# A change to a kernel

A Trainium2 kernel in raw Bass. Each change is traced through the code before it is run; then its result is given, and at the end why.

## The inputs

From the reference program:

~~~python
kernel_name = 'mk_early_fusion_d1_tok_img768_r4_62c36d'
~~~

The reference program's inputs, by name, type and shape:

~~~text
x: float32 [4, 32, 128, 128]
txt: float32 [4, 128, 192]
L0_tok_conv_w: float32 [128, 32, 8, 8]
L0_tok_conv_b: float32 [128]
L0_tok_ln1_g: float32 [2, 128]
L0_tok_ln1_b: float32 [2, 128]
L0_tok_qkv_w: float32 [2, 128, 1536]
L0_tok_out_w: float32 [2, 512, 128]
L0_tok_out_b: float32 [2, 128]
L0_tok_ln2_g: float32 [2, 128]
L0_tok_ln2_b: float32 [2, 128]
L0_tok_ff1_w: float32 [2, 128, 512]
L0_tok_ff1_b: float32 [2, 512]
L0_tok_ff2_w: float32 [2, 512, 128]
L0_tok_ff2_b: float32 [2, 128]
L0_tok_lnf_g: float32 [128]
L0_tok_lnf_b: float32 [128]
L0_tok_head_w: float32 [128, 192]
L0_tok_head_b: float32 [192]
L0_attn_g: float32 [512, 512]
L0_attn_attention_mask: float32 [1, 512]
L0_attn_Wq: float32 [192, 192]
L0_attn_bq: float32 [192]
L0_attn_Wv: float32 [192, 192]
L0_attn_bv: float32 [192]
L0_ffn_norm_scale: float32 [192]
L0_ffn_gate_w: float32 [16, 192]
L0_ffn_gate_b: float32 [16]
L0_ffn_mlp1_w: float32 [16, 768, 192]
L0_ffn_mlp1_b: float32 [16, 768]
L0_ffn_mlp2_w: float32 [16, 192, 384]
L0_ffn_mlp2_b: float32 [16, 192]
~~~

## The kernel

This version passes the check below. Parts that the changes do not touch are left out, as marked.

~~~python
import concourse.bass as bass
from concourse import mybir
from contextlib import ExitStack
import math
P = 128
NB, NPIX, D, KT = 4, 256, 128, 16
NT_IMG = NB * NPIX // P
LAYERS, INNER, HD, MLP = 2, 512, 64, 512
NPAIR = INNER // P
C, NH, DH = 192, 12, 16
NT = 12
KEYB = 12
QS = 1536
CB = C - P
# ... lines 15 to 19 left out
E, TOPK, FF = 16, 4, 384
# ... lines 21 to 23 left out
MT = (TOPK * QS - E) // P + E
# ... lines 25 to 28 left out
NW = 4
# ... lines 30 to 56 left out
def fusion_kernel(nc, patches, conv_w, cols, rows, qkv_w, out_w, ff1_w, ff2_w, head_w, txt,
# ... lines 58 to 61 left out
    with ctx:
        def sb(name, shape, dt=f32):
            return ctx.enter_context(nc.sbuf_tensor(name, shape, dt))
        def sem(name):
            return ctx.enter_context(nc.semaphore(name))
# ... lines 67 to 89 left out
        v_perm = carve(NT * C).rearrange("p (t c) -> p t c", t=NT)
# ... lines 91 to 97 left out
        b1_rows = carve(P)[0:E * 6]
# ... lines 99 to 128 left out
        b2_sb = mid[0:E, 8560:8560 + C]
# ... lines 130 to 136 left out
        sig = [mid[:, 2432 + i * FF:2816 + i * FF] for i in range(2)]
        prod = [mid[:, 3200 + i * FF:3584 + i * FF] for i in range(2)]
        actv = [mid[:, 3968 + i * FF:4352 + i * FF] for i in range(2)]
        yt = [mid[:, 5504 + i * C:5696 + i * C] for i in range(NW)]
        v_dram = nc.dram_tensor("v_dram", (QS, C), f32, kind="Internal").ap()
# ... lines 142 to 145 left out
        qv = sb("qv", [P, NT, 2 * C])
# ... lines 147 to 150 left out
        ones16 = sb("ones16", [P, P], f16)
# ... lines 152 to 157 left out
        bucket0 = sb("bucket0", [P, E])
# ... lines 159 to 165 left out
        cnt, tiles_e, ends = [qn[:, 16 * i:16 * i + 16] for i in range(3)]
# ... lines 167 to 190 left out
        mask = sb("mask", [P, E], f16)
        seen = sb("seen", [P, E], f16)
        slot_e = sb("slot_e", [P, E])
# ... lines 194 to 202 left out
        patch_in = [None, None] + [sem(f"patch_in{b}") for b in range(2, NB)]
# ... lines 204 to 209 left out
        acc_ready, acc_taken = sem("acc_ready"), sem("acc_taken")
        act_ready, act_taken = sem("act_ready"), sem("act_taken")
# ... lines 212 to 221 left out
        stack_ready, stack_in, tr_ready, tr_taken = sem("stack_ready"), sem("stack_in"), sem("tr_ready"), sem("tr_taken")
        vhead_ready = sem("vhead_ready")
        v_out, v_in = sem("v_out"), sem("v_in")
# ... lines 225 to 229 left out
        t_ready, mask_ready, slots_ready = sem("t_ready"), sem("mask_ready"), sem("slots_ready")
        rows_out = [sem("rows_out0"), sem("rows_out1")]
        base_ready = sem("base_ready")
        plan_cols_ready, plan_ready = sem("plan_cols_ready"), sem("plan_ready")
# ... lines 234 to 240 stand in the diff
        prod_ready, actv_ready = sem("prod_ready"), sem("actv_ready")
        y_psum, y_sb = sem("y_psum"), sem("y_sb")
        y_ready2, y_out = sem("y_ready2"), [sem("y_out0"), sem("y_out1")]
        zero_sums, sums_joined = sem("zero_sums"), sem("sums_joined")
        gd_ready, wexp_ready, token_ready = sem("gd_ready"), sem("wexp_ready"), sem("token_ready")
        combT_psum, combT_ready = sem("combT_psum"), sem("combT_ready")
# ... lines 247 to 269 left out
        def _(sp):
            for k in range(0, KT, KT // 4):
                ks = slice(k, k + KT // 4)
                sp.dma_start(convw_sb[:, ks, :], conv_w[:, ks, :]).then_inc(convw_in[k * 4 // KT], 16)
                sp.dma_start(patch_sb[0][:, ks, :], patches[0][:, ks, :]).then_inc(patch0_in[k * 4 // KT], 16)
            sp.dma_start(rows_sb, rows[:, 0:5 * D].broadcast_to([P, 5 * D])).then_inc(rows_in, 16)
            for k in range(0, KT, KT // 4):
                ks = slice(k, k + KT // 4)
                sp.dma_start(patch_sb[1][:, ks, :], patches[1][:, ks, :]).then_inc(patch1_in[k * 4 // KT], 16)
            for dst, src, s in ((cols_sb[:], cols, cols_in), (qkvw_sb, qkv_w, qkvw_in),
# ... lines 280 to 283 left out
                sp.dma_start(dst, src).then_inc(s, 16)
            for dst, src in ((wqva_sb, wqv_a), (wqvb_sb, wqv_b), (gatea_sb[:], gate_a), (gateb_sb[:], gate_b),
                             (nscale_sb[:], nscale.broadcast_to([P, C]))):
                sp.dma_start(dst, src).then_inc(small_in, 16)
            for b in range(NB):
                sp.dma_start(h_res[:, 3 * b + 2, :], txt[b]).then_inc(small_in, 16)
            sp.wait_ge(pool_step, 1)
            sp.dma_start(xs[SPARE:SPARE + NSPARE * P, :].rearrange("(t p) c -> p t c", p=P),
                         zero_rows[:].unsqueeze(1).broadcast_to([P, NSPARE, RW])).then_inc(spare_zero, 16)
            sp.dma_start(odd_sum.rearrange("(t p) c -> p t c", p=P),
                         zero_rows[:, 0:C].unsqueeze(1).broadcast_to([P, NT + 1, C])).then_inc(zero_sums, 16)
            sp.wait_ge(spare_zero, 16)
# ... lines 296 to 329 stand in the diff
            narrow = w1_b[0:CB, :].rearrange("p (e c) -> p e c", e=E)
            pieces = [(w2_sb[:, k * (E // 2) * 3 * C:(k + 1) * (E // 2) * 3 * C],
                       w2[:, k * (E // 2) * 3 * C:(k + 1) * (E // 2) * 3 * C], w_in) for k in range(2)]
            pieces += [(cat[:, e:e + 4, 0:768], wide[:, e:e + 4, :], w1_joined) for e in range(0, E, 4)]
            pieces += [(cat[HROW * half:HROW * half + CB, :, 768:W1C], narrow[:, :, half * FF:(half + 1) * FF], w1_joined)
                       for half in range(2)]
            sp.wait_ge(acc_taken, TOK_ACC)
            sp.wait_ge(act_taken, TOK_ACT)
            for n in range(1, NT):
                stacks(n, n % 2)
                if 2 <= n < 2 + len(pieces):
                    dst, src, s = pieces[n - 2]
                    sp.dma_start(dst, src).then_inc(s, 16)
            sp.wait_ge(w1_joined, 16 * 6)
            sp.wait_ge(plan_ready, 1)
            def load_weights(j, q):
                if not isinstance(j, int) or j >= NW:
                    sp.wait_ge(h_done, j * 2 - (2 * NW - 2))
                row = sp.value_load(exrow_i[0:1, bass.ds(j, 1)], min_val=0, max_val=(E - 1) * P)
                sp.dma_start(w1_tile[q], w1_cat[bass.ds(row, P), :]).then_inc(w1_in[q], 16)
            def load_rows(j, q):
                if not isinstance(j, int) or j >= NW:
                    sp.wait_ge(x_read, j - (NW - 1))
                    sp.wait_ge(x_copied, j - (NW - 1))
                row = sp.value_load(row_i[0:1, bass.ds(j, 1)], min_val=0, max_val=SPARE + (NSPARE - 1) * P)
                sp.dma_start(xt[q], xs[bass.ds(row, P), :]).then_inc(x_in[q], 16)
# ... lines 356 to 365 stand in the diff
                    load_weights(i * NW + q, q)
# ... lines 367 to 372 stand in the diff
            nc.gpsimd.memset(ident[:], 0.0).then_inc(consts_ready, 1)
            nc.gpsimd.memset(ones[:], 1.0).then_inc(consts_ready, 1)
            nc.gpsimd.memset(ones16[:], 1.0).then_inc(consts_ready, 1)
# ... lines 376 to 378 left out
            nc.gpsimd.affine_select(out=tri[:], in_=ones16[:], compare_op=ALU.is_gt, fill=0.0, base=0,
# ... lines 380 to 384 left out
            nc.gpsimd.memset(seen[:], 0.0).then_inc(consts_ready, 1)
            nc.gpsimd.memset(euler[:], math.e).then_inc(consts_ready, 1)
            for dst, pat, per_partition in ((iota_e, [[1, E]], 0), (bucket0, [[BUCKET, E]], 0), (token_no, [[P, NT]], 1)):
                nc.gpsimd.iota(dst[:], pattern=pat, base=0, channel_multiplier=per_partition,
                               allow_small_or_imprecise_dtypes=True).then_inc(consts_ready, 1)
            for i, dst in enumerate((*hnT[0], tT)):
                pool.wait_ge(consts_ready, NCONST - 3 + i)
                nc.gpsimd.memset(dst[CB:CB + 1, P:2 * P], 1.0).then_inc(consts_ready, 1)
            pool.wait_ge(consts_ready, NCONST)
            step(nc.gpsimd.iota(zero_rows[:, TOKEN:RW].bitcast(u32), pattern=[[0, 1]], base=DUMP, channel_multiplier=1))
            for k in range(2):
                pool.dma_start(out[DUMP + k * CB:DUMP + (k + 1) * CB, :],
                               zero_rows[k * CB:(k + 1) * CB, 0:C]).then_inc(rows_out[k], 16)
# ... lines 398 to 404 left out
            def norm_root(n):
                pool.wait_ge(ss_ready, n + 1)
                nc.gpsimd.tensor_tensor(nrm[:], ss[:], phalf[:, 0:NH], ALU.pow).then_inc(nrm_ready, 1)
            norms, qs, jobs = 0, 0, 0
            for stage, l, b, tiles in schedule():
# ... lines 410 to 412 left out
                if stage == "PT" and tiles[0] == 2:
                    pool.wait_ge(acc_taken, ctx_jobs)
# ... lines 415 to 419 left out
                    for i, t in enumerate(hnT[1]):
                        pool.wait_ge(consts_ready, NCONST + 5 + i)
                        nc.gpsimd.memset(t[CB:CB + 1, P:2 * P], 1.0).then_inc(consts_ready, 1)
# ... lines 423 to 427 left out
                if stage == "T" and l < LAYERS:
# ... lines 429 to 432 left out
                    nc.gpsimd.tensor_tensor(x, x, rows_sb[:, off:off + D].unsqueeze(1).broadcast_to([P, 2, D]),
                                            ALU.add).then_inc(xbias_ready, 1)
                if stage == "Q":
                    for t in (2 * b, 2 * b + 1):
# ... lines 437 to 439 left out
                        nc.gpsimd.tensor_tensor(v, v, qrec[:, t, :].unsqueeze(2).broadcast_to([P, 8, HD]),
                                                ALU.mult).then_inc(qnorm_ready, 1)
# ... lines 442 to 445 left out
            pool.wait_ge(acc_taken, TOK_ACC)
            pool.wait_ge(act_taken, TOK_ACT)
# ... lines 448 to 450 left out
            def head_v(n, r):
                nc.gpsimd.tensor_copy(vhead[r][:, :, 0:DH], v_perm[:, :, bass.ds(n * DH, DH)]).then_inc(vhead_ready, 1)
            def route(r):
# ... lines 454 to 463 stand in the diff
            def base_add(r):
                hr = h_res[:, bass.ds(r, 1), :].rearrange("p a c -> p (a c)")
                nc.gpsimd.tensor_tensor(hr, hr, ln[:], ALU.add).then_inc(base_ready, 1)
# ... lines 467 to 475 stand in the diff
            def pool_head(n, par, old=True, prep2=True):
                pool.wait_ge(oacc_ready, n)
                head_v(n + 1, 1 - par)
                if old:
                    weights(n - 2)
# ... lines 481 to 487 stand in the diff
            pool.wait_ge(v_in, 16 * NB)
            head_v(0, 0)
            pool.wait_ge(buckets_zero, 16 * E)
# ... lines 491 to 494 left out
            with pool.Fori(0, 4) as i:
# ... lines 496 to 499 left out
            step.rebase(before + 8 * POOL_STEPS)
            pool_head(NT - 2, 0, prep2=False)
            nc.gpsimd.iota(edges, pattern=[[P, NT]], base=0, channel_multiplier=0,
# ... lines 503 to 516 stand in the diff
                if before is not None:
                    pool.wait_ge(y_out[r], before)
                pool.wait_ge(sig_ready, j + 1)
                pool.wait_ge(prod_ready, j + 1)
                if not isinstance(j, int) or j >= 2:
                    pool.wait_ge(y_psum, j - 1)
                nc.gpsimd.tensor_tensor(actv[r], prod[r], sig[r], ALU.mult).then_inc(actv_ready, 1)
            def add_rows(j, q, before):
                r = q % 2
                if before is not None:
                    pool.wait_ge(y_out[r], before)
                held_wait(pool, y_ready2, j + 1)
                nc.gpsimd.indirect_dma_start(
                    sums[r], bass.IndirectOffsetOnAxis(ap=tok_idx[q], axis=0), yt[q], None,
                    compute_op=ALU.add).then_inc(y_out[r], 16)
            expert(0, 0)
            expert(1, 1)
            expert(2, 0)
            pool.wait_ge(out_init, 16)
            add_rows(0, 0, None)
            expert(3, 1)
            pool.wait_ge(zero_sums, 16)
            add_rows(1, 1, None)
            expert(4, 0)
# ... lines 541 to 551 stand in the diff
            pool.wait_ge(y_out[1], 16 * (MT // 2))
# ... lines 553 to 559 stand in the diff
            def acc_job():
                if acc[0] >= 2:
                    pe.wait_ge(acc_taken, acc[0] - 1)
                acc[0] += 1
                return bank((acc[0] - 1) % 2)
            def act_job():
                if acts[0] >= 2:
                    pe.wait_ge(act_taken, acts[0] - 1)
                acts[0] += 1
                return bank(2 + (acts[0] - 1) % 2)
            b7 = bank(7)
# ... lines 571 to 574 left out
            for stage, l, b, tiles in schedule():
                mine = (2 * b, 2 * b + 1) if b is not None else ()
# ... lines 577 to 602 left out
                if stage == "A":
                    if b == 0 and l == 0:
                        pe.wait_ge(qkvw_in, 16)
                    pe.wait_ge(act_taken, t_job[b])
# ... lines 607 to 648 left out
                if stage == "W":
                    pe.wait_ge(tokw_in, 16 * 4)
                    pe.wait_ge(acc_taken, ctx_job[b])
# ... lines 652 to 660 left out
                if stage == "K":
                    pe.wait_ge(trk_taken, trk_of[b])
                    pe.wait_ge(act_taken, v_job[b])
# ... lines 664 to 679 left out
                if stage == "D1":
                    pe.wait_ge(act_taken, t_job[b])
# ... lines 682 to 689 left out
                if stage == "D2":
                    pe.wait_ge(act_taken, hid_job[b])
# ... lines 692 to 697 left out
                if stage == "H":
                    pe.wait_ge(act_taken, t_job[b])
# ... lines 700 to 702 left out
                if stage == "PT":
                    pe.wait_ge(y_ready, norm_of[tiles])
# ... lines 705 to 712 left out
                if stage == "PP":
                    pe.wait_ge(small_in, 16 * 9)
                    pe.wait_ge(consts_ready, NCONST + 7)
                    pe.wait_ge(act_taken, pt_of[tiles])
                    for s in range(2):
                        o, h = act_job()[:, 0:2 * C], hnT[half_of[tiles]][s]
                        nc.tensor.matmul(o, h[:, 0:P], wqva_sb, start=True, stop=False)
                        nc.tensor.matmul(o, h[0:CB + 1, P:2 * P], wqvb_sb, start=False, stop=True).then_inc(act_ready, 1)
# ... lines 721 to 734 left out
            def weighted(n, par, kb):
# ... lines 736 to 739 left out
                for g in range(QG):
                    last = nc.tensor.matmul(oacc[32 * g:32 * g + 32, 0:QW], vhead[par][:, kb, :],
# ... lines 742 to 744 left out
            def out_transpose(r, job):
                pe.wait_ge(tr_taken, job)
                pe.wait_ge(oacc_ready, r + 1)
                for c in range(3):
                    last = nc.tensor.transpose(b7[:, c * P:(c + 1) * P], o_acc[:, c * P:(c + 1) * P], ident[:])
                last.then_inc(tr_ready, 1)
            def t_transpose(r, par, job):
                pe.wait_ge(tr_taken, job)
                pe.wait_ge(t_ready, r + 1)
                nc.tensor.transpose(b7[:, 0:P], t_row[par][:, 0:P], ident[:])
                nc.tensor.transpose(b7[0:CB, P:2 * P], t_row[par][:, P:C], ident[:]).then_inc(tr_ready, 1)
            def logits(job):
# ... lines 757 to 771 stand in the diff
                def ahead(kb):
                    if kb < KEYB:
                        scores(par, kb, n * KEYB + (kb - 1))
                    elif not last:
                        scores(1 - par, kb - KEYB, n * KEYB + (kb - 1))
                for kb in range(0, KEYB, 2):
# ... lines 778 to 782 left out
                    elif last:
                        if kb == 0: t_transpose(n - 2, par, base)
                        if kb == 2: logits(base + 2)
                        if kb == 8: t_transpose(n - 1, 1 - par, base + 4)
# ... lines 787 to 789 left out
                    else:
                        if kb == 0: t_transpose(n - 2, par, base)
# ... lines 792 to 801 left out
            pe.wait_ge(acc_taken, TOK_ACC)
            pe.wait_ge(act_taken, TOK_ACT)
# ... lines 804 to 806 left out
            pe.wait_ge(b1_in, 16)
            pe.wait_ge(trk_taken, trks)
            pe.wait_ge(ctxw_taken, ctxws)
            nc.tensor.transpose(b7[:, 0:E * 6], b1_rows, ident[0:E * 6, 0:E * 6]).then_inc(tr_ready, 1)
            pe_head(0, 0)
            pe_head(1, 1, old=False)
            with pe.Fori(0, 4) as i:
# ... lines 814 to 822 left out
            ranks(NT - 2, base)
            def weighted_bias(pair):
                for s in range(2):
                    t = 2 * pair + s
                    last = nc.tensor.matmul(bank(BIAS_BANK[pair])[:, s * C:s * C + C], combT[:, t * P:(t + 1) * P], b2_sb,
                                            start=True, stop=True)
                last.then_inc(bias_psum, 1)
            pe.wait_ge(combT_ready, 1)
            pe.wait_ge(b2_in, 16)
            weighted_bias(0)
# ... lines 833 to 856 stand in the diff
                o = bank(7 * (q % 2))
                nc.tensor.transpose(o[:, 0:P], xt[q][:, 0:P], ident[:])
                nc.tensor.transpose(o[:, P:2 * P], xt[q][:, P:2 * P], ident[:]).then_inc(x_read, 1)
            def mlp1(j, q, n_loaded, narrow_first=False):
                r = q % 2
                pe.wait_ge(xT_ready, j + 1)
                pe.wait_ge(w1_in[q], n_loaded)
                if not isinstance(j, int) or j >= 2:
                    pe.wait_ge(lin_ready, j - 1)
                banks = [bank(1 + 2 * half + r) for half in range(2)]
                def wide(begins, ends):
                    for half in range(2):
                        for c in range(3):
                            last = nc.tensor.matmul(banks[half][:, c * P:(c + 1) * P],
                                                    w1_t[q][:, half * FF + c * P:half * FF + (c + 1) * P], xtT[r][:, 0:P],
                                                    start=begins and c == 0, stop=ends and c == 2)
                        if ends:
                            last.then_inc(h_done, 1)
                def narrow(begins, ends):
                    for c in range(3):
                        for half in range(2):
                            rows_ = slice(HROW * half, HROW * half + CB)
                            last = nc.tensor.matmul(banks[half][:, c * P:(c + 1) * P], w1_h[q][rows_, c * P:(c + 1) * P],
                                                    xtT[r][rows_, P:2 * P], start=begins and c == 0, stop=ends and c == 2,
                                                    tile_position=(HROW * half, 0))
                            if ends and c == 2:
                                last.then_inc(h_done, 1)
                if narrow_first:
                    narrow(True, False)
                    wide(False, True)
                else:
                    wide(True, False)
                    narrow(False, True)
            def mlp2(j, r):
                ex = pe.value_load(ej_i[0:1, bass.ds(j, 1)], min_val=0, max_val=E - 1)
                pe.wait_ge(actv_ready, j + 1)
                if not isinstance(j, int) or j >= 2:
                    pe.wait_ge(y_sb, j - 1)
                for c in range(3):
                    last = nc.tensor.matmul(bank(5 + r)[:, 0:C], actv[r][:, c * P:(c + 1) * P],
                                            w2_sb[:, bass.ds((ex * 3 + c) * C, C)], start=(c == 0), stop=(c == 2))
                last.then_inc(y_psum, 1)
            def two_tiles(j, q, loaded):
                mlp1(j, q, loaded + 16)
                mlp1(j + 1, q + 1, loaded + 16, narrow_first=True)
                x_transpose(j + 2, (q + 2) % NW, loaded + 16 * ((q + 2) // NW + 1))
# ... lines 903 to 910 stand in the diff
            with pe.Fori(1, MT // NW) as i:
                for q in (0, 2):
                    two_tiles(i * NW + q, q, i * 16)
                    mlp2(i * NW + (q - 2), 0)
                    mlp2(i * NW + (q - 1), 1)
            two_tiles(MT - 3, 0, MT // NW * 16)
            mlp2(MT - 5, 0)
            mlp1(MT - 1, 2, MT // NW * 16 + 16)
            for j in range(MT - 4, MT):
                mlp2(j, j % 2)
        @block.scalar
        def _(act):
            acts = [0]
            def act_job():
                acts[0] += 1
                act.wait_ge(act_ready, acts[0])
                return bank(2 + (acts[0] - 1) % 2)
            act.wait_ge(cols_in, 16)
            kts, trks, acc, pts, half = 0, 0, 0, 0, {}
            for stage, l, b, tiles in schedule():
                if stage == "T":
                    i = half.get(b, 0)
# ... lines 933 to 935 left out
                    nc.scalar.activation(yT[:, b * NPIX:(b + 1) * NPIX], src[:, 0:NPIX], ACT.Identity,
                                         bias=cols_sb[:, o:o + 1], scale=cols_sb[:, g:g + 1]).then_inc(act_taken, 1)
                if stage == "A":
# ... lines 939 to 946 left out
                    for t in (2 * b, 2 * b + 1):
                        src = act_job()
                        nc.scalar.activation(v_tok[t], src, ACT.Identity).then_inc(act_taken, 1)
                    for s in range(2):
                        act.wait_ge(acc_taken, acc + s + 1)
# ... lines 952 to 957 left out
                if stage == "D1":
                    for hp in range(2):
# ... lines 960 to 964 left out
                        last.then_inc(act_taken, 1)
                if stage == "PT":
# ... lines 967 to 970 left out
                    nc.scalar.activation(both[0:CB, :, P:2 * P], src[0:CB, :, P:2 * P], ACT.Identity).then_inc(act_taken, 1)
                if stage == "PP":
                    for t in tiles:
                        src = act_job()
                        nc.scalar.activation(qv[:, t, :], src[:, 0:2 * C], ACT.Identity).then_inc(act_taken, 1)
# ... lines 976 to 992 left out
            for i, cols_ in enumerate((slice(0, (NT - 2) * P), slice((NT - 2) * P, NT * P))):
                act.wait_ge(combT_psum, i + 1)
                nc.scalar.activation(combT[:, cols_], ps[0:E, cols_], ACT.Identity).then_inc(combT_ready, 1)
# ... lines 996 to 1004 left out
            def sigmoid(j, r):
                act.wait_ge(glu_ready, j + 1)
                nc.scalar.activation(sig[r], glu[r], ACT.Sigmoid, scale=1.702).then_inc(sig_ready, 1)
            def y_tile(j, q, before=None):
# ... lines 1009 to 1011 left out
                act.wait_ge(y_psum, j + 1)
                nc.scalar.activation(yt[q], bank(5 + q % 2)[:, 0:C], ACT.Identity, scale=w_all[:, bass.ds(j, 1)]).then_inc(y_sb, 1)
                nc.scalar.activation(tok_idx[q], tok_all[:, bass.ds(j, 1)], ACT.Identity).then_inc(y_ready2, 1)
            def two_tiles(j, q):
                sigmoid(j, 0)
                x_copy(j + 2, (q + 2) % NW)
                if not isinstance(j, int) or j + 3 < MT:
                    x_copy(j + 3, (q + 3) % NW)
                sigmoid(j + 1, 1)
# ... lines 1021 to 1041 left out
        def _(dve):
# ... lines 1043 to 1072 left out
            b7 = bank(7)
# ... lines 1074 to 1108 left out
            kts, qs, trqs, ctxws, biases, acts, rest = 0, 0, 0, 0, 0, 0, None
            kt_of, bias_of, pt_jobs, head_lns = {}, {}, [], []
            for stage, l, b, tiles in schedule():
                mine = (2 * b, 2 * b + 1) if b is not None else ()
                if stage == "conv":
                    for t in mine:
                        src = acc_job()
                        nc.vector.tensor_tensor(x_res[:, t, :], src[:, 0:D], rows_sb[:, 0:D], ALU.add).then_inc(acc_taken, 1)
                    dve.wait_ge(acc_taken, acc[0])
# ... lines 1118 to 1121 left out
                if stage == "A":
# ... lines 1123 to 1129 left out
                    for t in mine:
                        src = acc_job().rearrange("p (h d) -> p h d", h=8)
                        step(nc.vector.reduce_max(qmax[:, t, :], src, AX.X))
                        nc.vector.tensor_tensor(q_tok[t].rearrange("p (h d) -> p h d", h=8), src,
                                                qmax[:, t, :].unsqueeze(2).broadcast_to([P, 8, HD]),
                                                ALU.subtract).then_inc(acc_taken, 1)
# ... lines 1136 to 1147 left out
                if stage == "K":
                    src = acc_job().rearrange("p (h n) -> p h n", h=NPAIR)
                    nc.vector.tensor_copy(ctx_bd[0:HD, b, :, 0:HD], src[0:HD, :, 0:HD])
                    nc.vector.tensor_copy(ctx_bd[HD:P, b, :, HD:P], src[HD:P, :, HD:P]).then_inc(acc_taken, 1)
# ... lines 1152 to 1154 left out
                if stage == "W":
                    ctxws += 1
                    dve.wait_ge(ctxw_ready, ctxws)
                    nc.vector.tensor_tensor(ctx_w[:, b, :, :], bank(7).rearrange("p (h n) -> p h n", h=NPAIR),
                                            krec8[:, :, b:b + 1].broadcast_to([P, NPAIR, D]),
                                            ALU.mult).then_inc(ctxw_taken, 1)
                if stage in ("C", "D2"):
                    dve.wait_ge(xbias_ready, bias_of[b])
                    for t in mine:
                        src = acc_job()
                        nc.vector.tensor_tensor(x_res[:, t, :], src[:, 0:D], x_res[:, t, :], ALU.add).then_inc(acc_taken, 1)
                    dve.wait_ge(acc_taken, acc[0])
# ... lines 1167 to 1171 left out
                if stage == "H":
                    dve.wait_ge(headb_in, 16)
                    for t in tiles:
                        src = acc_job()
                        nc.vector.tensor_tensor(h_res[:, t, :], src[:, 0:C], headb_sb, ALU.add).then_inc(acc_taken, 1)
                    dve.wait_ge(acc_taken, acc[0])
# ... lines 1178 to 1194 left out
                if stage == "S0":
                    dve.wait_ge(act_taken, acts)
# ... lines 1197 to 1203 left out
            dve.wait_ge(acc_taken, TOK_ACC)
            dve.wait_ge(act_taken, TOK_ACT)
            dve.wait_ge(tr_ready, 1)
# ... lines 1207 to 1209 left out
            nc.vector.tensor_scalar(b1_cols3[:, :, 1, :], b1_src[:, :, 1, :], 1.0, None, ALU.add).then_inc(tr_taken, 1)
            def output(r, job):
                dve.wait_ge(tr_ready, job + 1)
# ... lines 1213 to 1215 left out
                nc.vector.tensor_tensor(dst, src[:, :, :, 0:DH], o_rec[:].unsqueeze(3).broadcast_to([P, 3, QG, DH]),
                                        ALU.mult).then_inc(onrm_ready, 1)
                nc.vector.tensor_copy(bank_mark[:], ones[:, 0:1]).then_inc(tr_taken, 1)
            def norm_stats(r, par):
                hr = h_res[:, bass.ds(r, 1), :].rearrange("p a c -> p (a c)")
                dve.wait_ge(h_ready, r + 1)
                step(nc.vector.bn_stats(stat[0][:, 0, :], hr))
                nc.vector.memset(bank_mark[:], 0.0)
                nc.vector.bn_aggr(mv[0][:, 0, :], stat[0][:, 0, :]).then_inc(lmv_ready, 1)
            def norm_square(r, par):
# ... lines 1226 to 1229 left out
                step(nc.vector.tensor_tensor(sq[:], ln[:], ln[:], ALU.mult))
                nc.vector.reduce_sum(ms[:], sq[:], AX.X).then_inc(ms_ready, 1)
            def norm_rows(r, par, half):
                row = t_row[par]
                dve.wait_ge(rms_ready, r + 1)
                dve.wait_ge(rows_out[par], half * (16 * TOPK) + 16)
                nc.vector.scalar_tensor_tensor(row[:, 0:C], ln[:], rms[:], nscale_sb[:], ALU.mult,
                                               ALU.mult).then_inc(t_ready, 1)
                nc.vector.scalar_tensor_tensor(row[:, C:C + CB], ln[:, P:C], rms[:], nscale_sb[:, P:C], ALU.mult, ALU.mult)
                nc.vector.tensor_copy(row[:, TOKEN:RW].bitcast(u32), token_no[:, bass.ds(r, 1)])
            def tT_copy(job):
                dve.wait_ge(tr_ready, job + 1)
                nc.vector.tensor_copy(tT[:, 0:P], b7[:, 0:P])
                nc.vector.tensor_copy(tT[0:CB, P:2 * P], b7[0:CB, P:2 * P]).then_inc(tr_taken, 1)
            def choose(r, job):
                dve.wait_ge(tr_ready, job + 1)
                nc.vector.tensor_copy(logit[:], b7[:, 0:E]).then_inc(tr_taken, 1)
                held_wait(dve, tr_taken, job + 1)
                step(nc.vector.max(top8[:], logit[:]))
                nc.vector.tensor_scalar(gd[:], top8[:, 0:TOPK], top8[:, 0:1], None, ALU.subtract).then_inc(gd_ready, 1)
                step(nc.vector.max_index(top_i[:], top8[:], logit[:]))
                step(nc.vector.tensor_copy(top_f[:], top_i[:, 0:TOPK]))
                step(nc.vector.tensor_tensor(onehot[:], iota_e[:].unsqueeze(1).broadcast_to([P, TOPK, E]),
# ... lines 1253 to 1261 stand in the diff
                step(nc.vector.reduce_sum(slot_f[:], slot_oh[:], AX.X))
                nc.vector.tensor_copy(slot_u[par][:], slot_f[:]).then_inc(slots_ready, 1)
            def weigh(r, par):
                comb = comb_all[:, bass.ds(r, 1), :].rearrange("p a e -> p (a e)")
                dve.wait_ge(wexp_ready, r + 1)
                nc.vector.tensor_tensor(slot_oh[:], onehot[:], wexp[:].unsqueeze(2).broadcast_to([P, TOPK, E]), ALU.mult)
                step(nc.vector.reduce_sum(wsum[:], wexp[:], AX.X))
                nc.vector.reduce_sum(slot_e[:], slot_oh[:].rearrange("p k e -> p e k"), AX.X)
                step(nc.vector.reciprocal(wrec[:], wsum[:]))
                nc.vector.tensor_scalar(t_row[par][:, COMB:TOKEN], slot_e[:], wrec[:], None, ALU.mult)
                step(nc.vector.tensor_scalar(comb, slot_e[:], wrec[:], None, ALU.mult))
            def dve_head(n, par, half, old=True, prep2=True):
# ... lines 1274 to 1279 left out
                if old:
                    weigh(n - 2, par)
                    place(n - 2, par, base + 2)
# ... lines 1283 to 1285 left out
                norm_rows(n - 1, 1 - par, half)
# ... lines 1287 to 1292 left out
            with dve.Fori(0, 4) as i:
# ... lines 1294 to 1303 left out
            norm_stats(NT - 2, 0)
            weigh(NT - 3, 1)
            norm_square(NT - 2, 0)
            place(NT - 3, 1, base + 3)
# ... lines 1308 to 1328 stand in the diff
            step(nc.vector.reduce_sum(tiles_e, over, AX.X))
            step(nc.vector.tensor_tensor_scan(ends, ones[:, 0:E], tiles_e, 0.0, ALU.mult, ALU.add))
            step(nc.vector.tensor_scalar(done_e, ends, token_no[:, 0:1], None, ALU.is_le))
            step(nc.vector.reduce_sum(ej, done_e, AX.X))
            step(nc.vector.tensor_tensor(done_t, done_e, tiles_e, ALU.mult))
            step(nc.vector.reduce_sum(sj, done_t, AX.X))
            step(nc.vector.tensor_tensor(tmpj, token_no[:, 0:1], sj, ALU.subtract))
            step(nc.vector.tensor_scalar(rowj, ej, float(BUCKET), None, ALU.mult))
# ... lines 1337 to 1347 stand in the diff
                dve.wait_ge(bias_psum, t // 2 + 1)
                pair = h_res[:, t:t + 2, :].rearrange("p t c -> p (t c)")
                nc.vector.tensor_tensor(pair, pair, bank(BIAS_BANK[t // 2])[:, 0:2 * C], ALU.add).then_inc(bias_added, 1)
            def clip(j, r):
                ex = dve.value_load(ej_i[0:1, bass.ds(j, 1)], min_val=0, max_val=E - 1)
                dve.wait_ge(h_done, j * 2 + 1)
                if not isinstance(j, int) or j >= 2:
                    dve.wait_ge(actv_ready, j - 1)
                for c in range(3):
                    last = nc.vector.tensor_scalar(glu[r][:, c * P:(c + 1) * P], bank(1 + r)[:, c * P:(c + 1) * P],
                                                   b1_cols[:, bass.ds(ex * 6 + c, 1)], 7.0, ALU.add, ALU.min)
                last.then_inc(glu_ready, 1)
                dve.wait_ge(h_done, j * 2 + 2)
                for c in range(3):
                    last = nc.vector.tensor_scalar(lin[r][:, c * P:(c + 1) * P], bank(3 + r)[:, c * P:(c + 1) * P],
                                                   b1_cols[:, bass.ds(ex * 6 + (3 + c), 1)], 8.0, ALU.add, ALU.min)
                last.then_inc(lin_ready, 1)
                dve.wait_ge(lin_ready, j + 1)
# ... lines 1366 to 1375 stand in the diff
    from concourse import mybir
    from concourse.bass_utils import run_bass_kernel_spmd as run
    a = {k.replace("L0_", ""): np.asarray(v) for k, v in inputs.items()}
    cc = np.ascontiguousarray
# ... lines 1380 to 1418 left out
~~~

## The check

Each version is built for the chip and then run in the instruction-level simulator with its race detector on. The run must end, and the outputs must be finite and agree with the reference within bounds. A version can fail by a data race, a semaphore race, a deadlock, NaN or inf, wrong values, a read of memory that it has not written, or a refusal by the build. The simulator fills memory that was never written with NaN and refuses most reads of bytes that still belong to an earlier tile.

## Change 1, to the kernel above

~~~diff
--- before.py
+++ after.py
@@ -234,7 +234,7 @@
         spare_zero, buckets_zero = sem("spare_zero"), sem("buckets_zero")
         x_in, x_read = [sem(f"x_in{q}") for q in range(NW)], sem("x_read")
         b2_in, x_copied = sem("b2_in"), sem("x_copied")
-        b1_in = sem("b1_in")
+        b1_in, v_last_out = sem("b1_in"), sem("v_last_out")
         w1_in, w1_joined = [sem(f"w1_in{q}") for q in range(NW)], sem("w1_joined")
         xT_ready = sem("xT_ready")
         h_done, glu_ready, lin_ready, sig_ready = sem("h_done"), sem("glu_ready"), sem("lin_ready"), sem("sig_ready")
@@ -296,34 +296,44 @@
             for e in range(E):
                 sp.dma_start(xs[e * BUCKET:(e + 1) * BUCKET, :].rearrange("(a b) c -> a (b c)", a=P),
                              xs[SPARE:SPARE + BUCKET, :].rearrange("(a b) c -> a (b c)", a=P)).then_inc(buckets_zero, 16)
-            def stacks(n, par):
+            def stacks(n, par, between=None):
                 sp.wait_ge(stack_ready, n + 1)
                 if n >= 2:
                     sp.wait_ge(scores_ready, (n - 1) * KEYB)
                 sp.dma_start_transpose(out=keysT[par].rearrange("c (h n) -> c h n", n=P), in_=key_flat).then_inc(stack_in, 16)
+                if between is not None:
+                    between()
                 sp.dma_start_transpose(out=qrysT[par][:, 0:8 * P].rearrange("c (j n) -> c j n", n=P),
                                        in_=qry_flat).then_inc(stack_in, 16)
             v_rows = v_dram.rearrange("(t p) c -> p t c", p=P)
+            def values_out(tiles, acts, out):
+                sp.wait_ge(act_taken, acts)
+                for t in tiles:
+                    sp.dma_start(v_rows[:, t, :], qv[:, t, C:2 * C]).then_inc(out, 16)
+            def values_in(image, out, tiles_out):
+                sp.wait_ge(out, 16 * tiles_out)
+                ps_ = slice(image * (P // NB), (image + 1) * (P // NB))
+                sp.dma_start(v_perm[ps_], v_dram.rearrange("(t h) c -> t h c", h=NH)[ps_]).then_inc(v_in, 16)
             jobs = acts = sent = 0
             for stage, _, b, tiles in schedule():
                 jobs += ACC_JOBS.get(stage, 0)
                 acts += ACT_JOBS.get(stage, 0)
                 if stage == "C":
                     weights_read = jobs
-                if stage == "S2":
-                    sp.wait_ge(acc_taken, weights_read)
-                    stacks(0, 0)
-                    sp.dma_start(b1_rows, w1_b[CB:CB + 1, :].rearrange("o (k c) -> (o k) c", c=P)).then_inc(b1_in, 16)
-                    sp.dma_start(b2_sb, b2).then_inc(b2_in, 16)
                 if stage == "PP":
-                    sp.wait_ge(act_taken, acts)
-                    for t in tiles:
-                        sp.dma_start(v_rows[:, t, :], qv[:, t, C:2 * C]).then_inc(v_out, 16)
-                        sent += 1
-                    for image in {None: (), NB - 1: (NB - 2, NB - 1), NB - 2: ()}.get(b, (b,)):
-                        sp.wait_ge(v_out, 16 * sent)
-                        ps_ = slice(image * (P // NB), (image + 1) * (P // NB))
-                        sp.dma_start(v_perm[ps_], v_dram.rearrange("(t h) c -> t h c", h=NH)[ps_]).then_inc(v_in, 16)
+                    sent += len(tiles)
+                    if b == NB - 2:
+                        sp.wait_ge(acc_taken, weights_read)
+                        sp.dma_start(b1_rows, w1_b[CB:CB + 1, :].rearrange("o (k c) -> (o k) c", c=P)).then_inc(b1_in, 16)
+                        sp.dma_start(b2_sb, b2).then_inc(b2_in, 16)
+                    if b == NB - 1:
+                        stacks(0, 0, lambda: values_out(tiles, acts, v_last_out))
+                        values_in(NB - 2, v_out, sent - len(tiles))
+                        values_in(NB - 1, v_last_out, len(tiles))
+                    else:
+                        values_out(tiles, acts, v_out)
+                        if b is not None and b < NB - 2:
+                            values_in(b, v_out, sent)
             sp.wait_ge(v_in, 16 * NB)
             cat, wide = [t.rearrange(f"{a} c -> p e c", **k) for t, a, k in
                          ((w1_cat, "(e p)", dict(p=P)), (w1_a.rearrange("p (e c) -> e p c", e=E), "e p", {}))]
@@ -356,10 +366,10 @@
             load_weights(0, 0)
             for k in range(2):
                 sp.wait_ge(rows_out[k], 16 * (TOPK * NT // 2 + 1))
-            for j in range(NW):
+            load_rows(0, 0)
+            for j in range(1, NW):
                 load_rows(j, j)
-                if j + 1 < NW:
-                    load_weights(j + 1, j + 1)
+                load_weights(j, j)
             with sp.Fori(1, MT // NW) as i:
                 for q in range(NW):
                     load_rows(i * NW + q, q)
@@ -367,6 +377,7 @@
             for j in range(MT // NW * NW, MT):
                 load_rows(j, j % NW)
                 load_weights(j, j % NW)
+            sp.wait_ge(sums_joined, 16)
         @block.gpsimd
         def _(pool):
             step = Chain(pool, pool_step)
@@ -454,10 +465,11 @@
                 pool.wait_ge(onrm_ready, r + 1)
                 hr = h_res[:, bass.ds(r, 1), :].rearrange("p a c -> p (a c)")
                 nc.gpsimd.tensor_tensor(hr, hr, o_nrm[:], ALU.add).then_inc(h_ready, 1)
-            def route2(r):
+            def root_var(r):
                 held_wait(pool, lmv_ready, r + 1)
                 step(nc.gpsimd.tensor_scalar(vps[0][:, 0:1], mv[0][:, 0, 1:2], 1e-5, None, ALU.add))
                 nc.gpsimd.tensor_tensor(rstd[0][:, 0:1], vps[0][:, 0:1], nhalf[:, 0:1], ALU.pow).then_inc(lrstd_ready, 1)
+            def root_ms(r):
                 held_wait(pool, ms_ready, r + 1)
                 step(nc.gpsimd.tensor_scalar(mse[:], ms[:], 1.0 / C, 1e-5, ALU.mult, ALU.add))
                 nc.gpsimd.tensor_tensor(rms[:], mse[:], nhalf[:, 0:1], ALU.pow).then_inc(rms_ready, 1)
@@ -467,9 +479,9 @@
             def weights(r):
                 held_wait(pool, gd_ready, r + 1)
                 nc.gpsimd.tensor_tensor(wexp[:], euler[:], gd[:], ALU.pow).then_inc(wexp_ready, 1)
-            def scatter(r, par):
+            def scatter(r, par, ks=range(TOPK)):
                 held_wait(pool, slots_ready, r + 1)
-                for k in range(TOPK):
+                for k in ks:
                     nc.gpsimd.indirect_dma_start(
                         xs[:, :], bass.IndirectOffsetOnAxis(ap=slot_u[par][:, k:k + 1], axis=0),
                         t_row[par][:], None).then_inc(rows_out[par], 16)
@@ -481,7 +493,8 @@
                 if prep2:
                     norm_root(n + 2)
                 route(n - 1)
-                route2(n - 1)
+                root_var(n - 1)
+                root_ms(n - 1)
                 base_add(n - 1)
                 if old:
                     scatter(n - 2, par)
@@ -503,14 +516,18 @@
                            allow_small_or_imprecise_dtypes=True).then_inc(plan_consts, 1)
             route(NT - 2)
             weights(NT - 3)
-            route2(NT - 2)
+            root_var(NT - 2)
+            root_ms(NT - 2)
             base_add(NT - 2)
             scatter(NT - 3, 1)
             weights(NT - 2)
             route(NT - 1)
-            route2(NT - 1)
-            scatter(NT - 2, 0)
+            root_var(NT - 1)
+            scatter(NT - 2, 0, (0,))
+            root_ms(NT - 1)
+            scatter(NT - 2, 0, (1, 2))
             weights(NT - 1)
+            scatter(NT - 2, 0, (3,))
             base_add(NT - 1)
             scatter(NT - 1, 1)
             def expert(j, r, before=None):
@@ -541,11 +558,15 @@
             add_rows(2, 2, 16)
             expert(5, 1)
             add_rows(3, 3, 16)
-            with pool.Fori(1, MT // NW) as i:
+            with pool.Fori(1, MT // NW - 1) as i:
                 for q in range(NW):
                     expert(i * NW + (q + 2), q % 2, i * 32 + q // 2 * 16)
                     add_rows(i * NW + q, q, None)
-            expert(MT - 1, 0)
+            for q in range(NW):
+                j = (MT // NW - 1) * NW + q
+                if j + 2 < MT - 2:
+                    expert(j + 2, q % 2)
+                add_rows(j, q, j // 2 * 16)
             for j in range(MT // NW * NW, MT):
                 add_rows(j, j % NW, j // 2 * 16)
             pool.wait_ge(y_out[0], 16 * (MT // 2 + 1))
@@ -553,7 +574,6 @@
             pool.dma_start(out[0:DUMP, :].rearrange("(a b) c -> a (b c)", b=6),
                            odd_sum[0:DUMP, :].rearrange("(a b) c -> a (b c)", b=6),
                            max_dma_last_dim=4608, accum_op=ALU.add).then_inc(sums_joined, 16)
-            pool.wait_ge(sums_joined, 16)
         @block.tensor
         def _(pe):
             acc, acts, kts = [0], [0], [0]
@@ -757,15 +777,15 @@
                 pe.wait_ge(tr_taken, job)
                 nc.tensor.matmul(b7[:, 0:E], tT[:, 0:P], gatea_sb[:], start=True, stop=False)
                 nc.tensor.matmul(b7[:, 0:E], tT[0:CB + 1, P:2 * P], gateb_sb[:], start=False, stop=True).then_inc(tr_ready, 1)
-            def ranks(r, job):
+            def ranks(r, job, counts=False):
                 pe.wait_ge(tr_taken, job)
                 pe.wait_ge(mask_ready, r + 1)
                 nc.tensor.matmul(b7[:, 0:E], tri[:], mask[:], start=True, stop=False)
-                nc.tensor.matmul(b7[:, 0:E], ones16[:], seen[:], start=False, stop=True).then_inc(tr_ready, 1)
-            def counts(job):
-                pe.wait_ge(tr_taken, job)
-                pe.wait_ge(slots_ready, NT)
-                nc.tensor.matmul(b7[:, 0:E], ones16[:], seen[:], start=True, stop=True).then_inc(tr_ready, 1)
+                last = nc.tensor.matmul(b7[:, 0:E], ones16[:], seen[:], start=False, stop=True)
+                if counts:
+                    nc.tensor.matmul(b7[:, E:2 * E], ones16[:], mask[:], start=True, stop=False)
+                    last = nc.tensor.matmul(b7[:, E:2 * E], ones16[:], seen[:], start=False, stop=True)
+                last.then_inc(tr_ready, 1)
             def pe_head(n, par, old=True, last=False):
                 base = head_base(n)
                 first = isinstance(n, int) and n == 0
@@ -833,24 +853,24 @@
             weighted_bias(1)
             t_transpose(NT - 1, 1, base + 1)
             logits(base + 2)
+            ranks(NT - 1, base + 3, counts=True)
             weighted_bias(2)
-            ranks(NT - 1, base + 3)
             weighted_bias(3)
-            counts(base + 4)
+            pe.wait_ge(slots_ready, NT)
             for t in (NT - 2, NT - 1):
                 last = nc.tensor.transpose(ps[0:E, t * P:(t + 1) * P], comb_all[:, t, :], ident[:])
             last.then_inc(combT_psum, 1)
-            weighted_bias(4)
-            pe.wait_ge(combT_ready, 2)
-            weighted_bias(5)
-            pe.wait_ge(tr_taken, base + 5)
+            pe.wait_ge(tr_taken, base + 4)
             pe.wait_ge(plan_cols_ready, 1)
             for c in range(2):
                 last = nc.tensor.matmul(b7[0:1, c * P:(c + 1) * P], plan_cols[:, c:c + 1], ident[:], start=True, stop=True)
             last.then_inc(tr_ready, 1)
+            weighted_bias(4)
+            pe.wait_ge(combT_ready, 2)
+            weighted_bias(5)
             pe.wait_ge(w_in, 16 * 2)
             pe.wait_ge(plan_ready, 1)
-            pe.wait_ge(tr_taken, base + 6)
+            pe.wait_ge(tr_taken, base + 5)
             pe.wait_ge(bias_added, NT // 2)
             def x_transpose(j, q, n_loaded):
                 pe.wait_ge(x_in[q], n_loaded)
@@ -903,8 +923,11 @@
                 if not isinstance(j, int) or j + 3 < MT:
                     x_transpose(j + 3, (q + 3) % NW, loaded + 16 * ((q + 3) // NW + 1))
             x_transpose(0, 0, 16)
+            mlp1(0, 0, 16)
             x_transpose(1, 1, 16)
-            two_tiles(0, 0, 0)
+            mlp1(1, 1, 16, narrow_first=True)
+            x_transpose(2, 2, 16)
+            x_transpose(3, 3, 16)
             two_tiles(2, 2, 0)
             mlp2(0, 0)
             mlp2(1, 1)
@@ -1253,9 +1276,12 @@
                                              top_f[:].unsqueeze(2).broadcast_to([P, TOPK, E]), ALU.is_equal))
                 with nc.allow_low_precision(reason="a sum of zeros and ones"):
                     nc.vector.reduce_sum(mask[:], onehot[:].rearrange("p k e -> p e k"), AX.X).then_inc(mask_ready, 1)
-            def place(r, par, job):
+            def place(r, par, job, counts=False):
                 dve.wait_ge(tr_ready, job + 1)
-                nc.vector.tensor_tensor(slot_e[:], b7[:, 0:E], bucket0[:], ALU.add).then_inc(tr_taken, 1)
+                last = nc.vector.tensor_tensor(slot_e[:], b7[:, 0:E], bucket0[:], ALU.add)
+                if counts:
+                    last = nc.vector.tensor_copy(cnt, b7[:, E:2 * E])
+                last.then_inc(tr_taken, 1)
                 dve.wait_ge(tr_taken, job + 1)
                 step(nc.vector.tensor_tensor(slot_oh[:], onehot[:], slot_e[:].unsqueeze(1).broadcast_to([P, TOPK, E]), ALU.mult))
                 step(nc.vector.tensor_tensor(seen[:], seen[:], mask[:], ALU.add))
@@ -1308,21 +1334,18 @@
             norm_rows(NT - 2, 0, (NT - 2) // 2)
             tT_copy(base + 4)
             choose(NT - 2, base + 5)
-            weigh(NT - 2, 0)
             base += 7
             output(NT - 1, base - 1)
+            weigh(NT - 2, 0)
+            norm_stats(NT - 1, 1)
             place(NT - 2, 0, base)
-            norm_stats(NT - 1, 1)
             norm_square(NT - 1, 1)
             norm_rows(NT - 1, 1, (NT - 1) // 2)
             tT_copy(base + 1)
             choose(NT - 1, base + 2)
             weigh(NT - 1, 1)
-            place(NT - 1, 1, base + 3)
+            place(NT - 1, 1, base + 3, counts=True)
             dve.wait_ge(slots_ready, NT)
-            dve.wait_ge(tr_ready, base + 5)
-            nc.vector.tensor_copy(cnt, b7[:, 0:E]).then_inc(tr_taken, 1)
-            dve.wait_ge(tr_taken, base + 5)
             dve.wait_ge(plan_consts, 1)
             step(nc.vector.tensor_tensor(over, cnt.unsqueeze(2).broadcast_to([P, E, NT]),
                                          edges.unsqueeze(1).broadcast_to([P, E, NT]), ALU.is_gt))
@@ -1337,11 +1360,11 @@
             nc.vector.tensor_scalar(plan_cols[:, 0:1], ej, float(E - 1), None, ALU.min)
             nc.vector.scalar_tensor_tensor(plan_cols[:, 1:2], tmpj, float(P), rowj, ALU.mult,
                                            ALU.add).then_inc(plan_cols_ready, 1)
-            dve.wait_ge(tr_ready, base + 6)
+            dve.wait_ge(tr_ready, base + 5)
             nc.vector.tensor_copy(ej_i, b7[0:1, 0:MT])
             nc.vector.tensor_copy(row_i, b7[0:1, P:P + MT])
             nc.vector.tensor_scalar(exrow_i, b7[0:1, 0:MT], float(P), None, ALU.mult).then_inc(tr_taken, 1)
-            dve.wait_ge(tr_taken, base + 6)
+            dve.wait_ge(tr_taken, base + 5)
             nc.vector.tensor_copy(bank_mark[:], ones[:, 0:1]).then_inc(plan_ready, 1)
             dve.wait_ge(base_ready, NT)
             for t in range(0, NT, 2):
@@ -1366,10 +1389,20 @@
                 nc.vector.scalar_tensor_tensor(prod[r], lin[r], -6.0, glu[r], ALU.max, ALU.mult).then_inc(prod_ready, 1)
             for j in range(4):
                 clip(j, j % 2)
-            with dve.Fori(2, MT // 2) as i:
+            with dve.Fori(2, MT // 2 - 1) as i:
                 for r in (0, 1):
                     clip(i * 2 + r, r)
+            def product(j, r):
+                dve.wait_ge(prod_ready, j + 1)
+                dve.wait_ge(sig_ready, j + 1)
+                dve.wait_ge(y_psum, j - 1)
+                nc.vector.tensor_tensor(actv[r], prod[r], sig[r], ALU.mult).then_inc(actv_ready, 1)
+            clip(MT - 3, 0)
+            clip(MT - 2, 1)
+            dve.wait_ge(actv_ready, MT - 2)
+            product(MT - 2, 1)
             clip(MT - 1, 0)
+            product(MT - 1, 0)
 def kernel(**inputs):
     import numpy as np
     import concourse.bacc as bacc
~~~

### Trace

1. Hunks in order.
- Semaphore `v_last_out` is added.
- SP `stacks` gains `between`. `values_out`/`values_in` are split out. The `b1_rows`/`b2_sb` loads move from S2 to PP of image 2, and `stacks(0, 0)` moves to PP of image 3.
- SP reorders the first four loads and takes the final `sums_joined` wait from Pool.
- Pool: `route2` becomes `root_var` + `root_ms`, and `scatter(NT-2, 0)` is issued in three parts.
- Pool: the expert loop is one trip shorter and has a static tail.
- PE: the counts matmuls join `ranks(NT-1)` in b7. Bias jobs move, job numbers drop by one, and the first mlp1 calls are interleaved with transposes.
- DVE: `place` copies `cnt`, `weigh`/`norm_stats` move, and the last two products move from Pool to DVE.

2. Constants: MT = (6144-16)//128+16 = 47+16 = 63, so MT//NW = 15 and MT//2 = 31.

3. Values. Does the last v load read DRAM rows not yet landed? `values_in(NB - 2, v_out, sent - len(tiles))` waits for every store before the last PP. `values_in(NB - 1, v_last_out, len(tiles))` then waits for the last ones. Image 3 reads 32*12 = 384 rows, tiles 9 to 11. SP has passed both full counts when it issues that load. The text tiles (b None) precede PP of image 3, since the old code loaded image 3 there. The lambda runs at once, so `tiles` and `acts` are current. `v_in` still reaches 64.

4. Transposes. Ordinary stores now sit between two transposes issued from SP. The Trainium skill (DMA page) restricts transposes on two different streams and says a transpose next to ordinary DMAs needs nothing. `stack_in` still gets 32. Can SP block itself at `sp.wait_ge(stack_ready, n + 1)`? The printed v consumers are Pool's `head_v` calls, first after the whole schedule at `pool.wait_ge(v_in, 16 * NB)`, so no printed producer of `stack_ready` awaits the v stores.

5. Early `b1_rows`/`b2_sb`. Could they overwrite a weight still being read? The wait `acc_taken >= weights_read` still stands before them, but `weights_read` is now the count at the last C before PP of image 2. Whether the last C of image 3 precedes that place depends on `schedule()`, and the overlay is in left-out carve lines. The printed lines show no conflict; this stays the residual risk.

6. SP prologue: rows 0, then rows 1/weights 1 up to 3. All have j < NW, so no conditional wait moves; the slots are distinct. The end of the kernel still waits for `sums_joined`, now on SP.

7. Roots and scatter at the end. Pool runs route(11), root_var(11), scatter(10) k=0, root_ms(11), k=1,2, weights(11), k=3. DVE runs output(11), weigh(10), norm_stats(11), place(10), norm_square(11), norm_rows(11). norm_stats needs `h_ready` 12 from route(11), which follows weights(10) on Pool, so weigh(10) is served too. The k=0 part needs `slots_ready` 11 from place(10), before norm_square. norm_square gets `lrstd_ready` from root_var, already issued. weights(11) needs `gd_ready` 12 from choose(11), whose chain needs `rms_ready` 12, issued before it. norm_rows(11) needs `rows_out[1]` at 5*64+16 = 336: odd scatters 1,3,5,7,9 give 320 plus 16. No cycle. t_row[0] and slot_u[0] have no later writer, so the late k=3 part reads intact data.

8. DVE reuse: weigh(10) ends in a `step` before place(10) rewrites slot_e. norm_stats in between uses stat[0] and mv[0]. Row 10's root_var was consumed by norm_square(10) before that point.

9. Counts. Does the second start=True spoil the rank sum in b7[:, 0:16]? The PSUM page says `first_mm` clears bits, not data, over the bank. The first group is finished by then, so its data stays; columns 16:32 overwrite with ones*mask and then add ones*seen. seen holds tiles 0..10 and mask tile 11, the same total as the old updated seen. Place updates seen only after `tr_ready`, which the last matmul raises.
`cnt` is copied before the same `tr_taken` increment, and DVE waits for it.

10. Job numbers: output base-1, ranks(10) base, tT base+1, logits base+2, ranks(11) base+3. `tr_taken` reaches base+4, PE waits base+4, plan raises `tr_ready` to base+5, DVE waits base+5 and raises taken to base+5, which PE waits for. All agree.

11. Bias banks. comb transposes still wait `slots_ready` NT, after weigh(11). They use ps columns 1280..1535, bank 2. weighted_bias(4) follows plan in b7. A bias bank equal to 7 would have been trampled by the old plan matmul before the DVE add, so bank 7 is not among them. weighted_bias(5) still waits `combT_ready` 2.

12. First PE tiles: mlp1(0) needs `xT_ready` 1 and w1_in[0] 16, both independent of x_transpose(1). mlp1(1) keeps narrow_first, and transposes 2 and 3 follow as before.

13. Pool loop: i = 1..13 gives experts 6..57 and adds 4..55. Static: expert 58, add 56, expert 59, add 57, expert 60, add 58, add 59, then 60..62. Add 56 waits 28*16 = 448 on y_out[0] (adds 0..54 even, 28). Add 60 waits 480 (30). Final totals are 32*16 and 31*16, as waited.

14. DVE tail: the loop covers clips 4..59, then 60, 61. `actv_ready >= 61` means experts 0..60. product(61) waits prod 62, sig 62 and y_psum 60 (mlp2(59) has read actv[1]). clip(62) writes prod[0], read by expert 60, ordered by actv_ready 61. product(62) waits y_psum 61.
Can Pool's and DVE's increments of actv_ready be confused? DVE waits for Pool's last value before its first increment, so values 62 and 63 are only DVE's.

15. Cycle at the tail? product(61) needs mlp2(59), after mlp1(62) on PE. mlp1(62) needs `lin_ready` 61 from clip(60), already done, and xT 63 from ACT after sigmoid(60). mlp2(59) needs y_sb 58, tile 57. ACT's tail order is left out, but nothing printed places tile 57 behind sigmoid(62). sigmoid(61) follows x_copy(62), whose transpose PE issued before mlp2(58). No printed cycle. The operands are SBUF slices starting at the same partition, legal on the vector engine.

16. No fault follows from the printed lines. The riskiest new access is the DVE write of actv[1]/actv[0], closed by `dve.wait_ge(actv_ready, MT - 2)` with `dve.wait_ge(y_psum, j - 1)`. The unproven spot is the early `b1_rows` load, whose fault would be a race. The forecast is a pass.

Verdict before the run: it passes the check (chance of passing: 80 in 100).

### Result

The version passed the check. It also gave the right result on a Trainium2 chip.

## Why change 1 passed

A near version failed with a semaphore race:

~~~text
SemaphoreRace: SP (I-132) waits for semaphore $152 v_out >= 160, which can be met by SP (I-123) (incremented it to 144), SP (I-124) (incremented it to 160) and also by SP (I-128) (incremented it to 176), SP (I-129) (incremented it to 192): on hardware the wait may pass after either.
~~~

From that version to this one:

~~~diff
--- before.py
+++ after.py
@@ -235,5 +235,5 @@
         x_in, x_read = [sem(f"x_in{q}") for q in range(NW)], sem("x_read")
         b2_in, x_copied = sem("b2_in"), sem("x_copied")
-        b1_in = sem("b1_in")
+        b1_in, v_last_out = sem("b1_in"), sem("v_last_out")
         w1_in, w1_joined = [sem(f"w1_in{q}") for q in range(NW)], sem("w1_joined")
         xT_ready = sem("xT_ready")
@@ -307,10 +307,10 @@
                                        in_=qry_flat).then_inc(stack_in, 16)
             v_rows = v_dram.rearrange("(t p) c -> p t c", p=P)
-            def values_out(tiles, acts):
+            def values_out(tiles, acts, out):
                 sp.wait_ge(act_taken, acts)
                 for t in tiles:
-                    sp.dma_start(v_rows[:, t, :], qv[:, t, C:2 * C]).then_inc(v_out, 16)
-            def values_in(image, tiles_out):
-                sp.wait_ge(v_out, 16 * tiles_out)
+                    sp.dma_start(v_rows[:, t, :], qv[:, t, C:2 * C]).then_inc(out, 16)
+            def values_in(image, out, tiles_out):
+                sp.wait_ge(out, 16 * tiles_out)
                 ps_ = slice(image * (P // NB), (image + 1) * (P // NB))
                 sp.dma_start(v_perm[ps_], v_dram.rearrange("(t h) c -> t h c", h=NH)[ps_]).then_inc(v_in, 16)
@@ -328,11 +328,11 @@
                         sp.dma_start(b2_sb, b2).then_inc(b2_in, 16)
                     if b == NB - 1:
-                        stacks(0, 0, lambda: values_out(tiles, acts))
-                        values_in(NB - 2, sent - len(tiles))
-                        values_in(NB - 1, sent)
+                        stacks(0, 0, lambda: values_out(tiles, acts, v_last_out))
+                        values_in(NB - 2, v_out, sent - len(tiles))
+                        values_in(NB - 1, v_last_out, len(tiles))
                     else:
-                        values_out(tiles, acts)
+                        values_out(tiles, acts, v_out)
                         if b is not None and b < NB - 2:
-                            values_in(b, sent)
+                            values_in(b, v_out, sent)
             sp.wait_ge(v_in, 16 * NB)
             cat, wide = [t.rearrange(f"{a} c -> p e c", **k) for t, a, k in
@@ -566,5 +566,5 @@
                 j = (MT // NW - 1) * NW + q
                 if j + 2 < MT - 2:
-                    expert(j + 2, q % 2, (j + 2) // 2 * 16 - 16)
+                    expert(j + 2, q % 2)
                 add_rows(j, q, j // 2 * 16)
             for j in range(MT // NW * NW, MT):
~~~

The easiest place to break is SP's last "PP". The near version issues that stage's two stores between the transposes of `stacks(0, 0, ...)`, before the wait for image 2's load. All twelve tile stores raised `v_out`, so the total is 192. The wait `16 * (sent - len(tiles))` asked for 160.

The message names that pair. `v_out` >= 160 can be met by I-123 and I-124 (to 144 and 160), and also by I-128 and I-129 (to 176 and 192), already in flight. The Trainium skill's DMA page gives the same rule: engines finish independently, so with two DMAs in flight on one semaphore, the later one's early increments can fill the count of the earlier.

In the passing version the last two stores raise `v_last_out`. `values_in(NB - 2, v_out, sent - len(tiles))` waits for 160, the full total of `v_out`. `values_in(NB - 1, v_last_out, len(tiles))` waits for 32, the full total of the other. Image 3's load covers rows 1152 to 1535; SP has by then passed both waits.

The kernel before the change used one semaphore safely: every wait was `16 * sent`, with no later store issued.

The fourth hunk drops a wait for `j // 2 * 16` that the following `add_rows` makes itself. It has no part in the message.

The trace in hindsight. The forecast was right. Step 3 decided it, with the correct counts and both full totals. It did not ask whether the last stores could meet the `v_out` wait, which is why the second semaphore exists; step 16 put the main risk at `actv`.



Steps 5, 11, 12 and 15 rest partly on left-out lines: `schedule()` and the carves, the bias bank numbers, the first activation copies, and the activation tail. The pass settles for this build the doubt over the early `b1_rows` load and a cycle at the tail. The chip's right result agrees, but one right result does not prove an ordering.

To carry over. When DMAs are moved ahead of a wait on the semaphore they raise, check that the awaited value is the total of every increment issued so far. If the wait is for the earlier transfers alone, check that the later ones raise another semaphore or are ordered after the increments that the wait counts.
